# A change to a kernel

A Trainium2 kernel in Tile. Each change is traced through the code before it is run; then its result is given, and at the end why.

## The inputs

From the reference program:

~~~python
kernel_name = 'mk_seq_preln_d2_jaxref_r8_4ccac1'
~~~

The reference program's inputs, by name, type and shape:

~~~text
L0_attn_x: float32 [4, 1024, 128]
L0_attn_cpe1_w: float32 [128, 1, 3]
L0_attn_cpe1_b: float32 [128]
L0_attn_norm1_g: float32 [128]
L0_attn_norm1_b: float32 [128]
L0_attn_in_w: float32 [128, 128]
L0_attn_in_b: float32 [128]
L0_attn_actp_w: float32 [128, 128]
L0_attn_actp_b: float32 [128]
L0_attn_dwc_w: float32 [128, 1, 3]
L0_attn_dwc_b: float32 [128]
L0_attn_qk_w: float32 [128, 256]
L0_attn_qk_b: float32 [256]
L0_attn_lepe_w: float32 [128, 1, 3]
L0_attn_lepe_b: float32 [128]
L0_attn_out_w: float32 [128, 128]
L0_attn_out_b: float32 [128]
L0_attn_cpe2_w: float32 [128, 1, 3]
L0_attn_cpe2_b: float32 [128]
L0_attn_norm2_g: float32 [128]
L0_attn_norm2_b: float32 [128]
L0_attn_fc1_w: float32 [128, 512]
L0_attn_fc1_b: float32 [512]
L0_attn_fc2_w: float32 [512, 128]
L0_attn_fc2_b: float32 [128]
L0_ffn_centroids: float32 [64, 128]
L0_ffn_expert_biases: float32 [64]
L0_ffn_Ws_up: float32 [128, 64]
L0_ffn_Ws_down: float32 [64, 128]
L0_ffn_W_up: float32 [64, 128, 64]
L0_ffn_W_down: float32 [64, 64, 128]
L1_attn_Wq: float32 [128, 128]
L1_attn_Wk: float32 [128, 128]
L1_attn_Wv: float32 [128, 128]
L1_attn_Wo: float32 [128, 128]
L1_attn_bo: float32 [128]
L1_ffn_centroids: float32 [8, 128]
L1_ffn_ln_g: float32 [128]
L1_ffn_ln_b: float32 [128]
L1_ffn_w1: float32 [8, 128, 512]
L1_ffn_b1: float32 [8, 512]
L1_ffn_w2: float32 [8, 512, 128]
L1_ffn_b2: float32 [8, 128]
~~~

## The kernel

This version passes the check below. Parts that the changes do not touch are left out, as marked.

~~~python
from contextlib import ExitStack
import numpy as np
import ml_dtypes
import concourse.bacc as _bacc
import concourse.bass as bass
import concourse.tile as _tile
from concourse import mybir
from concourse.bass_utils import run_bass_kernel_spmd as _run
F32 = mybir.dt.float32
BF = mybir.dt.bfloat16
U32 = mybir.dt.uint32
AF = mybir.ActivationFunctionType
ALU = mybir.AluOpType
AX = mybir.AxisListType
PSUM = bass.MemoryType.PSUM
B, N, C, H, HD = 4, 1024, 128, 16, 8
T = B * N
NT = N // 128
EPS = 1e-5
NEG = -1e30
ECOLS = 8192
POLY = (-0.037, 0.481, -2.3, 4.917, -1.791)
VEC = ["cpe1_0", "cpe1_1", "cpe1_2", "cpe1_b", "dwc_0", "dwc_1", "dwc_2", "dwc_b",
# ... lines 24 to 26 left out
VI = {k: i for i, k in enumerate(VEC)}
WM = {}
# ... lines 29 to 33 left out
WMN = _o
ROWS = ["k_b", "fc2_b", "bo"] + [f"b2_{e}" for e in range(8)]
class Alloc:
    def __init__(self, pool):
        self.pool = pool
        self.n = 0
    def __call__(self, shape, dt=F32, tag=None, bufs=None):
        self.n += 1
        kw = {} if bufs is None else {"bufs": bufs}
        return self.pool.tile(list(shape), dt, tag=tag or f"u{self.n}", name=f"{tag or 'u'}_{self.n}", **kw)
class K:
    def __init__(self, tc, a, ctx):
        self.tc, self.a, self.nc = tc, a, tc.nc
        self.sb = Alloc(ctx.enter_context(tc.tile_pool(name="sb", bufs=1)))
        self.ps = Alloc(ctx.enter_context(tc.tile_pool(name="ps", bufs=1, space=PSUM)))
        self.dr = Alloc(ctx.enter_context(tc.tile_pool(name="dr", bufs=1, space=bass.MemoryType.DRAM)))
    def consts(self):
        nc, sb, a = self.nc, self.sb, self.a
        self.xv = a["x"].rearrange("(t p) c -> p t c", p=128)
        self.X = {}
# ... lines 54 to 57 left out
        self.rows = sb([128, 3 * C], F32, tag="rows")
        D = nc.sync.dma_start
        D(out=self.ident, in_=a["ident"])
        D(out=self.vec, in_=a["vec"])
        nq = WM["Wq"][0]
        D(out=self.wm[:, :nq], in_=a["wm"][:, :nq])
        D(out=self.rows, in_=a["rows"][0:3].rearrange("r c -> (r c)").partition_broadcast(128))
        self.rope = sb([128, 2, 128], F32, tag="rope")
        D(out=self.rope, in_=a["rope"])
        self.hm = sb([128, 128 + 16], F32, tag="hm")
        D(out=self.hm, in_=a["hm"])
        D(out=self.wm[:, nq:], in_=a["wm"][:, nq:])
        self.identb = sb([128, 128], BF, tag="identb")
        D(out=self.identb, in_=a["identb"])
        self.masks = sb([128, 2, 128], BF, tag="masks")
        D(out=self.masks, in_=a["masks"])
        self.eb = sb([128, 64], F32, tag="eb")
        D(out=self.eb, in_=a["eb"].partition_broadcast(128))
        self.wsd = sb([64, 128], F32, tag="wsd")
        D(out=self.wsd, in_=a["wsd"])
# ... lines 78 to 92 left out
    def att_consts(self):
        nc = self.nc
        one = self.E[0:3, :N // 2].bitcast(BF)
        nc.gpsimd.memset(one, 1.0)
        for t in self.va:
            nc.gpsimd.memset(t[:, :, :, 8:9], 1.0)
        for t in self.qst + self.q2st:
            nc.gpsimd.memset(t, 0.0)
        for r in range(2):
            nc.gpsimd.memset(self.kst[r * 64 + 32:r * 64 + 64], 0.0)
            nc.sync.dma_start(out=self.kst[r * 64 + 48:r * 64 + 51], in_=one.unsqueeze(1).broadcast_to([3, 8, N]))
    def load_x(self, b):
        self.X[b] = self.sb([128, NT, C], F32, tag="X", bufs=3)
        self.nc.sync.dma_start(out=self.X[b], in_=self.xv[:, b * NT:(b + 1) * NT])
    def v(self, name):
        return self.vec[:, VI[name]:VI[name] + 1]
    def w(self, name, lo=0, n=None):
        o, m = WM[name]
        return self.wm[:, o + lo:o + lo + (n or m)]
    def row(self, name):
        i = ROWS.index(name)
        return self.rows[:, i * C:(i + 1) * C]
    def ln_stats(self, src, n, tag):
        nc = self.nc
        st = self.sb([128, n, 6], F32, tag=tag + "st", bufs=2)
        mv = self.sb([128, n, 2], F32, tag=tag + "mv", bufs=2)
        for i in range(n):
            nc.vector.bn_stats(st[:, i], src[i])
            nc.vector.bn_aggr(mv[:, i], st[:, i])
        rs = self.sb([128, n], F32, tag=tag + "rs", bufs=2)
        nc.gpsimd.tensor_scalar(rs, mv[:, :, 1], EPS, None, op0=ALU.add)
        nc.gpsimd.tensor_tensor(rs, rs, self.mhalf[:, :n], op=ALU.pow)
        return mv, rs
    def norm_T(self, src, n, tag, evac):
        nc = self.nc
        mv, rs = self.ln_stats(src, n, tag)
        for i0 in range(0, n, 4):
            p = self.ps([128, 512], F32, tag="mm", bufs=2)
            for i in range(i0, i0 + 4):
                y = self.sb([128, 128], F32, tag="lny", bufs=3)
                nc.vector.tensor_scalar(y, src[i], mv[:, i, 0:1], rs[:, i:i + 1], op0=ALU.subtract, op1=ALU.mult)
                nc.tensor.transpose(p[:, (i - i0) * 128:(i - i0 + 1) * 128], y, self.ident)
            evac(p, i0)
    def conv(self, out, src, name, scale=None, bias=None, lo=0, n=N):
        nc = self.nc
        o = out[:, lo:lo + n]
        s1 = scale if scale is not None else self.v(name + "_1")
        if bias is None:
            nc.vector.tensor_scalar(o, src[:, 1 + lo:1 + lo + n], s1, None, op0=ALU.mult)
        else:
            nc.vector.tensor_scalar(o, src[:, 1 + lo:1 + lo + n], s1, bias, op0=ALU.mult, op1=ALU.add)
        nc.vector.scalar_tensor_tensor(o, src[:, lo:lo + n], self.v(name + "_0"), o, op0=ALU.mult, op1=ALU.add)
        nc.vector.scalar_tensor_tensor(o, src[:, 2 + lo:2 + lo + n], self.v(name + "_2"), o, op0=ALU.mult, op1=ALU.add)
    def padded(self, tag):
        t = self.sb([128, N + 2], F32, tag=tag)
        self.nc.gpsimd.memset(t[:, 0:1], 0.0)
        self.nc.gpsimd.memset(t[:, N + 1:N + 2], 0.0)
        return t
    SETS = {"A": "natural_log_exp_and_others", "B": "exp_and_others", "G": "gelu_and_others", "T": "gelu_apprx_tanh_and_others"}
    def after(self, later, earlier):
        self.tc.add_manual_dep(later, earlier.name, mybir.DependencyInfo(mybir.DependencyClass.NoSync, mybir.DependencyReason.DATA),
                               reason="activation table order")
    def table(self, t):
        if self.tab == t:
            return
        p = self.nc.scalar.preload_act_table_set(self.SETS[t]).ins
        for i in self.bound + (self.exps_open if t in "GT" else []):
            self.after(p, i)
        if t in "GT":
            self.exps_open = []
        if self.pre is not None:
            self.after(p, self.pre)
        self.bound = []
        if self.tab in (None, "G"):
            self.pre_e = p
        self.tab, self.pre = t, p
    def act(self, kind, *args, **kw):
        i = self.nc.scalar.activation(*args, **kw).ins
        if kind == "E":
            assert self.tab in ("A", "B")
            self.exps_open.append(i)
            self.after(i, self.pre_e)
        else:
            assert self.tab == kind, (self.tab, kind)
            self.bound.append(i)
            self.after(i, self.pre)
    def mm(self, shape=(128, 512), dt=F32):
        return self.ps(list(shape), dt, tag="mm", bufs=2)
    def silu(self, out, u, u_sc, bias, t):
        nc = self.nc
        self.act('B', t, u, AF.Tanh, bias=u_sc, scale=0.5)
        nc.vector.tensor_scalar(out, u, bias, 0.5, op0=ALU.add, op1=ALU.mult)
        nc.vector.scalar_tensor_tensor(out, t, 1.0, out, op0=ALU.add, op1=ALU.mult)
    def mlla(self, b):
        nc, sb = self.nc, self.sb
        mm = self.mm
        V = nc.vector
        halves = ((0, 512), (512, 512))
        yield "A", 1
        X = self.X[b]
# ... lines 193 to 197 left out
        x1 = sb([128, N], F32, tag="x1")
# ... lines 199 to 212 left out
        for lo, n in halves:
# ... lines 214 to 217 left out
        for lo, n in halves:
# ... lines 219 to 221 left out
            t = sb([128, 512], F32, tag="el", bufs=2)
# ... lines 223 to 227 left out
        for lo, n in halves:
            yield "B", 1
            t = sb([128, 512], F32, tag="el", bufs=2)
# ... lines 231 to 250 left out
            e = sb([128, 512], F32, tag="el", bufs=2)
# ... lines 252 to 271 left out
        for lo, n in halves:
# ... lines 273 to 275 left out
            e = sb([128, 512], F32, tag="el", bufs=2)
# ... lines 277 to 292 left out
        for h, (lo, n) in enumerate(halves):
# ... lines 294 to 307 left out
        for lo, n in halves:
# ... lines 309 to 313 left out
        x3 = sb([128, N], F32, tag="x1")
# ... lines 315 to 329 left out
        for h, (lo, n) in enumerate(halves):
# ... lines 331 to 344 left out
    def router(self, b, c):
        nc, sb = self.nc, self.sb
        V = nc.vector
        yield "A", 1
        X = self.X[b]
# ... lines 350 to 360 left out
        V.tensor_tensor(bi, ap, self.eb.unsqueeze(1).broadcast_to([128, 4, 64]), op=ALU.add)
        self.act('E', sg, ap, AF.Exp, scale=-1.0)
        V.tensor_scalar(sg, sg, 1.0, None, op0=ALU.add)
# ... lines 364 to 368 left out
        V.tensor_tensor(rp, rp, bi, op=ALU.not_equal)
        V.tensor_tensor(sg, sg, rp, op=ALU.mult)
        sm = sb([128, 4], F32, tag="r_sm")
        V.tensor_reduce(sm, sg, axis=AX.X, op=ALU.add)
        V.tensor_scalar(sm, sm, 1e-8, None, op0=ALU.add)
        V.reciprocal(sm, sm)
        V.scalar_tensor_tensor(sg, sg, 0.5, sm.unsqueeze(2).broadcast_to([128, 4, 64]), op0=ALU.mult, op1=ALU.mult)
        yield "A", 1
        tp = self.mm((64, 512))
        for i in range(4):
            nc.tensor.transpose(tp[:, i * 128:(i + 1) * 128], sg[:, i], self.ident)
        cw = sb([64, 512], F32, tag="el", bufs=2)
# ... lines 381 to 383 left out
    def experts(self, b, c):
        nc, sb, ps = self.nc, self.sb, self.ps
        cwd = self.cwd[c]
        wr = hd = None
        for p in range(33):
            yield "B", 2
            if p == 0:
                xf = self.xf[c]
                acc = ps([128, 512], F32, tag="acc")
                if b == 0:
                    E = self.E
# ... lines 395 to 401 left out
                    cwr = [sb([128, N], F32, tag=t) for t in ("x1", "act", "kt")]
# ... lines 403 to 416 left out
            t = sb([128, 512], F32, tag="el", bufs=2) if b else sb([128, 1024], F32, tag="L", bufs=2)[:, :512]
# ... lines 418 to 427 left out
        y = sb([128, 512], F32, tag="el", bufs=2)
# ... lines 429 to 434 left out
    def moe(self, b):
        self.xf = {}
        yield from self.router(b, 0)
        yield from self.router(b, 1)
        yield from self.experts(b, 0)
        yield from self.experts(b, 1)
        self.ready = b
    def side(self):
        for b in range(1, B):
            yield from self.moe(b)
            if b + 1 < B:
                self.load_x(b + 1)
                yield from self.mlla(b + 1)
    def parts(self, x, key, lo, n):
        nc, sb = self.nc, self.sb
        G = nc.gpsimd
# ... lines 451 to 457 left out
        runs = ((0, 0, 3), (3, 1, 2), (5, 2, 1)) if key != "k" else ((0, None, 3), (3, None, 2), (5, 0, 1))
        for c, pt, m in runs:
            src = p[:, :m, :n] if pt is None else p[:, pt:pt + 1, :n].broadcast_to([128, m, n])
            nc.sync.dma_start(out=o[:, c:c + m], in_=src)
    def stack(self, dst, key, lo, n):
        v = self.scr[key].rearrange("(t r d) c n -> r (d c) t n", t=8, r=2)
        for r in range(2):
            d = dst[r * 64:r * 64 + 48]
            self.nc.sync.dma_start(out=d if key == "k" else d[:, :, r], in_=v[r, :, :, lo:lo + n])
    def att_proj(self, b):
        nc, sb = self.nc, self.sb
        X = self.X[b]
        self.qf = sb([128, N], F32, tag="qf")
        for h in range(2):
            lo = h * 512
            xa = sb([128, 512], F32, tag="xa", bufs=2)
            self.norm_T([X[:, h * 4 + i] for i in range(4)], 4, "ln", lambda p, i0: nc.scalar.copy(xa, p))
            p = self.mm()
            nc.tensor.matmul(p, lhsT=self.w("Wk"), rhs=xa, start=True, stop=True)
            kf = sb([128, 512], F32, tag="kf")
            nc.scalar.mul(kf, p, float(1.0 / np.sqrt(HD)))
            self.parts(kf, "k", lo, 512)
            p = self.mm()
            nc.tensor.matmul(p, lhsT=self.w("Wq"), rhs=xa, start=True, stop=True)
            nc.scalar.copy(self.qf[:, lo:lo + 512], p)
            self.parts(self.qf[:, lo:lo + 512], "q", lo, 512)
            p = self.mm((128, 4, H, 8))
            for i in range(4):
                nc.tensor.matmul(p[:, i].rearrange("p h d -> p (h d)"), lhsT=xa[:, i * 128:(i + 1) * 128],
                                 rhs=self.w("Wv"), start=True, stop=True)
            nc.vector.tensor_copy(self.va[b % 2][:, h * 4:h * 4 + 4, :, 0:8], p)
    def fill(self, ib, hp, off):
        nc, ps = self.nc, self.ps
        n = 128 * (ib + 1)
        qs = self.qst[ib // 2 % 2]
        qsl = slice(ib % 2 * 128, ib % 2 * 128 + 128)
        if n <= 512:
            t = ps([128, 2, 512], F32, tag="big", bufs=2)
            S = [t[:, 0, :n], t[:, 1, :n]]
        else:
            S = [ps([128, 1024], F32, tag="big", bufs=2)[:, :n] for _ in range(2)]
# ... lines 499 to 506 left out
        for r in range(2):
            h = 2 * hp + r
            nc.vector.tensor_scalar(self.E[:, off + r * n:off + (r + 1) * n], S[r], 1.0, None, op0=ALU.mult, op1=ALU.max,
                                    accum_out=st["m"][:, h:h + 1])
        nc.gpsimd.tensor_scalar(st["nm"][:, 2 * hp:2 * hp + 2], st["m"][:, 2 * hp:2 * hp + 2], -1.0, 0.0, op0=ALU.mult, op1=ALU.add)
    def exps(self, ib, hp, off):
        n = 128 * (ib + 1)
        st = self.st[ib]
        for r in range(2):
            h = 2 * hp + r
            e = self.E[:, off + r * n:off + (r + 1) * n]
            self.act('E', e, e, AF.Exp, bias=st["nm"][:, h:h + 1], accum_out=st["Z"][:, h:h + 1])
        self.nc.gpsimd.tensor_scalar(st["Zs"][:, 2 * hp:2 * hp + 2], st["Z"][:, 2 * hp:2 * hp + 2], 1e-9, 0.0, op0=ALU.mult, op1=ALU.add)
    def lns(self, ib, hp, off):
        n = 128 * (ib + 1)
        st = self.st[ib]
        for r in range(2):
            h = 2 * hp + r
            e = self.E[:, off + r * n:off + (r + 1) * n]
            L = self.sb([128, 1024], F32, tag="L", bufs=2)[:, :n]
            self.act('A', L, e, AF.Ln, bias=st["Zs"][:, h:h + 1])
            self.nc.vector.tensor_tensor_reduce(L, e, L, 1.0, 0.0, op0=ALU.mult, op1=ALU.add, accum_out=st["A"][:, h:h + 1])
    def stats(self, ib):
        self.st[ib] = {k: self.sb([128, H], F32, tag="st" + k, bufs=3) for k in ("m", "nm", "Z", "Zs", "A")}
    def entropy(self, ib):
        nc, sb = self.nc, self.sb
        st = self.st[ib]
        V, G = nc.vector, nc.gpsimd
        isl = slice(ib * 128, ib * 128 + 128)
        rz, Hh, pl, be = (sb([128, H], F32, tag=f"s{i}", bufs=2) for i in range(4))
        V.reciprocal(rz, st["Z"])
        self.act('A', Hh, st["Z"], AF.Ln)
        V.tensor_tensor(rz, st["A"], rz, op=ALU.mult)
        V.tensor_tensor(Hh, Hh, rz, op=ALU.subtract)
        V.tensor_scalar(pl, Hh, POLY[0], POLY[1], op0=ALU.mult, op1=ALU.add)
        V.tensor_tensor(pl, pl, Hh, op=ALU.mult)
        V.scalar_tensor_tensor(pl, pl, POLY[2], Hh, op0=ALU.add, op1=ALU.mult)
        V.scalar_tensor_tensor(pl, pl, POLY[3], Hh, op0=ALU.add, op1=ALU.mult)
        V.tensor_scalar(be, Hh, 0.5, None, op0=ALU.is_gt)
        V.scalar_tensor_tensor(pl, pl, POLY[4], be, op0=ALU.add, op1=ALU.mult)
        V.tensor_scalar(be, pl, 1.0, None, op0=ALU.max)
        bmb = sb([128, 2, 3, 8], BF, tag="s5", bufs=2)
        r0 = sb([128, 2, 8], F32, tag="s6", bufs=2)
        G.tensor_tensor(r0, be.rearrange("p (t r) -> p r t", r=2), st["nm"].rearrange("p (t r) -> p r t", r=2), op=ALU.mult)
        G.tensor_copy(bmb[:, :, 0], r0)
        G.tensor_tensor(r0, r0, bmb[:, :, 0], op=ALU.subtract)
        G.tensor_copy(bmb[:, :, 1], r0)
        G.tensor_tensor(bmb[:, :, 2], r0, bmb[:, :, 1], op=ALU.subtract)
        pb = self.big()
        tp = pb[:48, 512:576].bitcast(BF)
        nc.tensor.transpose(tp, bmb.rearrange("p r a t -> p (r a t)"), self.identb)
        ts = sb([48, 128], BF, tag="s7", bufs=2)
        V.tensor_copy(ts, tp)
        nc.sync.dma_start(out=self.bms.rearrange("r a t n -> (r a t) n")[:, isl], in_=ts)
        bb = sb([128, H, 8], F32, tag="s8")
        G.tensor_copy(bb, be.unsqueeze(2).broadcast_to([128, H, 8]))
        bp = pb[:, :128]
        nc.tensor.transpose(bp, bb.rearrange("p h d -> p (h d)"), self.ident)
        q2 = sb([128, 128], F32, tag="s8")
        V.tensor_tensor(q2, self.qf[:, isl], bp, op=ALU.mult)
        self.parts(q2, "Q", ib * 128, 128)
        if ib % 2 == 0:
            qt = ib // 2
            d = self.q2st[qt % 2]
            self.stack(d, "Q", qt * 256, 256)
            for r in range(2):
                nc.sync.dma_start(out=d[r * 64 + 48:r * 64 + 51, :, r], in_=self.bms[r, :, :, qt * 256:qt * 256 + 256])
    def p2(self, b, qt, g, jb):
        nc, sb, ps = self.nc, self.sb, self.ps
        nj = 2 * qt + 2
        if jb == 0:
            if g == 0:
                self.ots = sb([128, 4, 256], F32, tag="ots")
            self.ot = ps([128, 256], F32, tag="ot")
            nc.tensor.matmul(self.ot, lhsT=self.masks[0:1, 1, :], rhs=self.masks[0:1].rearrange("p a n -> p (a n)"), start=True, stop=False)
        ot = self.ot
        i0 = max(0, 128 * jb - 256 * qt)
        diag = jb >= 2 * qt
        q2 = self.q2st[qt % 2]
        S = ps([128, 2, 2, 256], F32, tag="big", bufs=2)
# ... lines 587 to 591 left out
        if diag:
            for r in range(2):
                nc.tensor.matmul(S[:, r, :, i0:i0 + 128], lhsT=self.identb,
                                 rhs=self.masks[:, 1:2].broadcast_to([128, 2, 128]), start=False, stop=True)
        pt = sb([128, 1024], F32, tag="PT", bufs=2).rearrange("p (r k n) -> p r k n", r=2, k=2)
        self.act('E', pt[:, :, :, i0:], S[:, :, :, i0:], AF.Exp)
        for k in range(2):
            for r in range(2):
                hq = 2 * k + r
                nc.tensor.matmul(ot[hq * 32:hq * 32 + 9, i0:], lhsT=self.va[b % 2][:, jb, 4 * g + hq],
                                 rhs=pt[:, r, k, i0:], start=False, stop=(jb == nj - 1))
        if jb == nj - 1:
            nc.vector.tensor_copy(self.ots[:, g], ot)
            if g == 3:
                self.p2_out(b, qt)
    def big(self):
        return self.ps([128, 1024], F32, tag="big", bufs=2)
    def p2_out(self, b, qt):
        nc, sb = self.nc, self.sb
        tm = self.big().rearrange("p (i g h d) -> p i g h d", i=2, g=4, h=4)
        for i in range(2):
            for g in range(4):
                nc.tensor.transpose(tm[:, i, g].rearrange("p h d -> p (h d)"), self.ots[:, g, i * 128:i * 128 + 128], self.ident)
        rz = sb([128, 2, 16, 1], F32, tag="rz")
        tv = tm.rearrange("p i g h d -> p i (g h) d")
        nc.vector.reciprocal(rz, tv[:, :, :, 8:9])
        on = sb([128, 2, 16, 8], F32, tag="on")
        nc.vector.tensor_tensor(on, tv[:, :, :, 0:8], rz.broadcast_to([128, 2, 16, 8]), op=ALU.mult)
        p = self.big()
        for i in range(2):
            nc.tensor.transpose(p[:, i * 128:i * 128 + 128], on[:, i].rearrange("p h d -> p (h d)"), self.ident)
        onT = sb([128, 256], F32, tag="on")
        nc.scalar.copy(onT, p[:, :256])
        p = self.big()
        for i in range(2):
            nc.tensor.matmul(p[:, i * 128:i * 128 + 128], lhsT=onT[:, i * 128:i * 128 + 128], rhs=self.w("Wo"), start=True, stop=True)
        xs = self.X[b][:, qt * 2:qt * 2 + 2]
        nc.vector.tensor_tensor(xs, xs, p[:, :256].rearrange("p (i c) -> p i c", i=2), op=ALU.add)
    def dump(self, b):
        self.nc.sync.dma_start(out=self.a["out"].rearrange("(t p) c -> p t c", p=128)[:, b * NT:(b + 1) * NT], in_=self.X[b])
    def tail_setup(self):
        self.base = self.dr([T, 2 * C], F32, tag="base")
        self.sc = self.sb([128, 8, T // 128], F32, tag="sc")
    def tail_consts(self):
        nc, sb = self.nc, self.sb
        D = nc.sync.dma_start
        self.tri = sb([128, 128], BF, tag="r1s")
        D(out=self.tri, in_=self.a["tri"])
        self.oneb = sb([128, 128], BF, tag="z")
        nc.gpsimd.memset(self.oneb, 1.0)
        self.b2r = sb([128, 8, C], F32, tag="kt")
        D(out=self.b2r, in_=self.a["rows"][3:11].partition_broadcast(128))
        self.cst = sb([128, 6, 15], F32, tag="hm")
        D(out=self.cst, in_=self.a["cst"].rearrange("a b -> (a b)").partition_broadcast(128).rearrange("p (a b) -> p a b", a=6))
        self.iob = sb([128, 128 + 4], BF, tag="rope")
        D(out=self.iob, in_=self.a["iob"].partition_broadcast(128))
        self.tp = sb([128, 32, 2], BF, tag="rows")
        D(out=self.tp, in_=self.a["tp"])
    def tail_pre(self, b):
        nc, sb = self.nc, self.sb
        X = self.X[b]
        for h in range(2):
            t0 = b * NT + h * 4
            bt = sb([128, 4, 256], F32, tag="L", bufs=2)
            mv, rs = self.ln_stats([X[:, h * 4 + i] for i in range(4)], 4, "ln")
            for i in range(4):
                nc.vector.tensor_scalar(bt[:, i, :128], X[:, h * 4 + i], mv[:, i, 0:1], rs[:, i:i + 1], op0=ALU.subtract, op1=ALU.mult)
            mv, rs = self.ln_stats([bt[:, i, :128] for i in range(4)], 4, "ln")
            p = self.big()
            for i in range(4):
                n0 = bt[:, i, 128:]
                nc.vector.tensor_scalar(n0, bt[:, i, :128], mv[:, i, 0:1], rs[:, i:i + 1], op0=ALU.subtract, op1=ALU.mult)
                nc.tensor.transpose(p[:, i * 128:(i + 1) * 128], n0, self.ident)
            nc.gpsimd.tensor_tensor(bt[:, :, :128], bt[:, :, :128], X[:, h * 4:h * 4 + 4], op=ALU.add)
            nc.sync.dma_start(out=self.base.rearrange("(t p) c -> p t c", p=128)[:, t0:t0 + 4], in_=bt)
            nT = sb([128, 512], F32, tag="xa", bufs=2)
            nc.vector.tensor_scalar(nT, p[:, :512], self.v("lng"), self.v("lnb"), op0=ALU.mult, op1=ALU.add)
            s = p[:, 512:544].rearrange("p (t e) -> p t e", t=4)
            for i in range(4):
                nc.tensor.matmul(s[:, i], lhsT=nT[:, i * 128:(i + 1) * 128], rhs=self.w("cent2"), start=True, stop=True)
            nc.vector.tensor_copy(self.sc[:, :, t0:t0 + 4], s.rearrange("p t e -> p e t"))
    def tail(self):
        nc, sb, ps = self.nc, self.sb, self.ps
        V = nc.vector
        nt = T // 128
        self.tail_consts()
        sc = self.sc
        mm2 = sb([128, 16], F32, tag="t_mm")
        V.tensor_reduce(mm2[:, :8], sc, axis=AX.X, op=ALU.max)
        V.tensor_reduce(mm2[:, 8:], sc, axis=AX.X, op=ALU.min)
        V.tensor_scalar(mm2[:, 8:], mm2[:, 8:], -1.0, None, op0=ALU.mult)
        p = ps([16, 128], F32, tag="mm", bufs=2)
        nc.tensor.transpose(p, mm2, self.ident)
        m1 = sb([16, 1], F32, tag="t_m1")
        V.tensor_reduce(m1, p, axis=AX.X, op=ALU.max)
        dg = sb([16, 16 + 128], F32, tag="t_dg")
        V.tensor_scalar(dg[:, :16], self.ident[:16, :16], m1, None, op0=ALU.mult)
        V.memset(dg[:, 16:], 1.0)
        p = ps([128, 16], F32, tag="mm", bufs=2)
        nc.tensor.matmul(p, lhsT=dg[:, 16:], rhs=dg[:, :16], start=True, stop=True)
        V.tensor_copy(mm2, p)
        rg = sb([128, 8], F32, tag="t_rg")
        V.tensor_tensor(rg, mm2[:, :8], mm2[:, 8:], op=ALU.add)
        V.tensor_scalar(rg, rg, 1e-30, None, op0=ALU.max)
        V.reciprocal(rg, rg)
        V.tensor_scalar(rg, rg, float(2 ** 24 - 128), None, op0=ALU.mult)
        V.tensor_tensor(sc, sc, mm2[:, 8:].unsqueeze(2).broadcast_to([128, 8, nt]), op=ALU.add)
        V.tensor_tensor(sc, sc, rg.unsqueeze(2).broadcast_to([128, 8, nt]), op=ALU.mult)
        ki = sb([128, 8, nt], mybir.dt.int32, tag="on")
        V.tensor_scalar(ki, sc, 32.0, None, op0=ALU.add)
        V.tensor_copy(sc, ki)
        tk = sb([128, nt], F32, tag="t_tk")
        V.memset(tk, 0.0)
        yield
        for e in range(8):
            sel = sb([128, nt], BF, tag="t_sel", bufs=2)
            if e < 7:
                ke = sb([128, nt], F32, tag="t_ke", bufs=2)
                V.scalar_tensor_tensor(ke, tk, -float(2 ** 26), sc[:, e], op0=ALU.mult, op1=ALU.add)
                b = sb([128, 1], F32, tag="t_b", bufs=2)
                V.memset(b, 0.0)
                for j in range(6):
                    step = float(16 ** (5 - j))
                    cm = sb([128, 2048], BF, tag="PT", bufs=2)[:, :15 * nt].rearrange("p (a t) -> p a t", a=15)
                    V.scalar_tensor_tensor(cm, ke.unsqueeze(1).broadcast_to([128, 15, nt]), b,
                                           self.cst[:, j].unsqueeze(2).broadcast_to([128, 15, nt]), op0=ALU.subtract, op1=ALU.is_ge)
                    cn = sb([128, 15], BF, tag="t_cn", bufs=2)
                    with nc.allow_low_precision("counts up to 32"):
                        V.tensor_reduce(cn, cm, axis=AX.X, op=ALU.add)
                    p = ps([128, 15], F32, tag="mm", bufs=2)
                    nc.tensor.matmul(p, lhsT=self.oneb, rhs=cn, start=True, stop=True)
                    m = sb([128, 16], F32, tag="t_m", bufs=2)
                    V.tensor_scalar(m[:, :15], p, 512.0, 0.0, op0=ALU.is_ge, op1=ALU.add, accum_out=m[:, 15:16])
                    b2 = sb([128, 1], F32, tag="t_b", bufs=2)
                    V.scalar_tensor_tensor(b2, m[:, 15:16], step, b, op0=ALU.mult, op1=ALU.add)
                    b = b2
                    yield
                gt = sb([128, nt], BF, tag="t_gt", bufs=2)
                eq = sb([128, nt], BF, tag="t_eq", bufs=2)
                cg = sb([128, 1], F32, tag="t_cg", bufs=2)
                V.tensor_scalar(eq, ke, b, None, op0=ALU.is_equal)
                V.tensor_scalar(gt, ke, b, 0.0, op0=ALU.is_gt, op1=ALU.add, accum_out=cg)
                ex = sb([128, nt], F32, tag="t_ex", bufs=2)
                exb = sb([128, nt], BF, tag="t_exb", bufs=2)
                V.tensor_tensor_scan(ex, eq, eq, 0.0, op0=ALU.add, op1=ALU.bypass)
                V.scalar_tensor_tensor(exb, ex, cg, eq, op0=ALU.add, op1=ALU.subtract)
                p = ps([128, nt], F32, tag="mm", bufs=2)
                nc.tensor.matmul(p, lhsT=self.tri, rhs=eq, start=True, stop=False)
                nc.tensor.matmul(p, lhsT=self.oneb, rhs=exb, start=False, stop=True)
                V.scalar_tensor_tensor(eq, p, 512.0, eq, op0=ALU.is_lt, op1=ALU.mult)
                V.tensor_tensor(sel, eq, gt, op=ALU.add)
                V.tensor_tensor(tk, tk, sel, op=ALU.add)
            else:
                V.tensor_scalar(sel, tk, -1.0, 1.0, op0=ALU.mult, op1=ALU.add)
            yield
            ex = sb([128, nt], F32, tag="t_ex", bufs=2)
            exb = sb([128, nt], BF, tag="t_exb", bufs=2)
            V.tensor_tensor_scan(ex, sel, sel, 0.0, op0=ALU.add, op1=ALU.bypass)
            V.tensor_tensor(exb, ex, sel, op=ALU.subtract)
            p = ps([128, nt], F32, tag="mm", bufs=2)
            nc.tensor.matmul(p, lhsT=self.tri, rhs=sel, start=True, stop=False)
            nc.tensor.matmul(p, lhsT=self.oneb, rhs=exb, start=False, stop=True)
            pos = sb([128, nt], F32, tag="t_pos", bufs=2)
            r = sb([128, nt], F32, tag="t_r", bufs=2)
            q = sb([128, nt], F32, tag="t_q", bufs=2)
            V.tensor_copy(pos, p)
            V.tensor_scalar(r, pos, 128.0, None, op0=ALU.is_ge)
            V.scalar_tensor_tensor(r, pos, 256.0, r, op0=ALU.is_ge, op1=ALU.add)
            V.scalar_tensor_tensor(r, pos, 384.0, r, op0=ALU.is_ge, op1=ALU.add)
            V.scalar_tensor_tensor(q, r, -128.0, pos, op0=ALU.mult, op1=ALU.add)
            rh = sb([128, nt, 4], BF, tag="t_rh", bufs=2)
            V.tensor_tensor(rh, r.unsqueeze(2).broadcast_to([128, nt, 4]), self.iob[:, 128:].unsqueeze(1).broadcast_to([128, nt, 4]), op=ALU.is_equal)
            V.tensor_tensor(rh, rh, sel.unsqueeze(2).broadcast_to([128, nt, 4]), op=ALU.mult)
            vv = sb([128, nt, 2, 4], BF, tag="t_vv", bufs=2)
            for i in range(2):
                V.tensor_tensor(vv[:, :, i], rh, self.tp[:, :, i].unsqueeze(2).broadcast_to([128, nt, 4]), op=ALU.mult)
            p = ps([128, 8], F32, tag="mm", bufs=2)
            for t in range(nt):
                oh = sb([128, 128], BF, tag="lny", bufs=3)
                V.tensor_scalar(oh, self.iob[:, :128], q[:, t:t + 1], None, op0=ALU.is_equal)
                nc.tensor.matmul(p, lhsT=oh, rhs=vv[:, t].rearrange("p a b -> p (a b)"), start=(t == 0), stop=(t == nt - 1))
            lo = sb([128, 4], F32, tag="t_lo", bufs=2)
            V.tensor_copy(lo, p[:, 4:8])
            ix = sb([128, 4], U32, tag="t_ix", bufs=2)
            V.scalar_tensor_tensor(ix, p[:, 0:4], 128.0, lo, op0=ALU.mult, op1=ALU.add)
            yield
            wt = sb([128, N + 2], F32, tag=("padA", "padB")[e % 2])
            w1, w2 = wt[:, :512], wt[:, 512:1024]
            nc.sync.dma_start(out=w1, in_=self.a["w1"][e])
            nc.sync.dma_start(out=w2, in_=self.a["w2"][e])
            g = sb([128, 4, 2 * C], F32, tag="x1")
            for i in range(4):
                nc.gpsimd.indirect_dma_start(out=g[:, i], out_offset=None, in_=self.base,
                                             in_offset=bass.IndirectOffsetOnAxis(ap=ix[:, i:i + 1], axis=0))
            p = ps([128, 512], F32, tag="mm", bufs=2)
            for i in range(4):
                nc.tensor.transpose(p[:, i * 128:(i + 1) * 128], g[:, i, C:], self.ident)
            nT = sb([128, 512], F32, tag="tm", bufs=2)
            V.tensor_scalar(nT, p, self.v("lng"), self.v("lnb"), op0=ALU.mult, op1=ALU.add)
            V.tensor_tensor(g[:, :, :C], g[:, :, :C], self.b2r[:, e].unsqueeze(1).broadcast_to([128, 4, C]), op=ALU.add)
            hd = sb([128, 4, 512], F32, tag="hd")
            for c in range(4):
                p = ps([128, 512], F32, tag="mm", bufs=2)
                nc.tensor.matmul(p, lhsT=w1[:, c * 128:(c + 1) * 128], rhs=nT, start=True, stop=True)
                self.act('T', hd[:, c], p, AF.Gelu_apprx_tanh, bias=self.v(f"b1_{e * 4 + c}"))
                yield
            p = ps([128, 4, 128], F32, tag="mm", bufs=2)
            for i in range(4):
                for c in range(4):
                    nc.tensor.matmul(p[:, i], lhsT=hd[:, c, i * 128:(i + 1) * 128], rhs=w2[:, c * 128:(c + 1) * 128],
                                     start=(c == 0), stop=(c == 3))
            o = sb([128, 4, C], F32, tag="act")
            V.tensor_tensor(o, g[:, :, :C], p, op=ALU.add)
            for i in range(4):
                nc.gpsimd.indirect_dma_start(out=self.a["out"], out_offset=bass.IndirectOffsetOnAxis(ap=ix[:, i:i + 1], axis=0),
                                             in_=o[:, i], in_offset=None)
            yield
class Side:
    def __init__(self, gen):
        self.g = gen
        self.next = next(gen, None)
        self.done = 0.0
    def step(self):
        c = self.next[1]
        self.next = next(self.g, None)
        self.done += c
        return c
    @property
    def kind(self):
        return self.next[0] if self.next else None
SIDE_TOTAL = (206.0, 206.0, 150.0, 0.0)
def build(tc, a, upto=4):
    with ExitStack() as ctx:
# ... lines 825 to 833 left out
        while pro.kind:
            table("G" if pro.kind == "G" else "B")
            pro.step()
        k.load_x(1)
        s0, s1 = Side(k.moe(0)), Side(k.mlla(1))
        while s0.kind or s1.kind:
            p = s1 if s1.kind and (not s0.kind or s1.done * 2.2 < s0.done - 6) else s0
            table("G" if p.kind == "G" else "B")
            p.step()
        k.att_consts()
        if upto == 4:
            k.tail_setup()
        side = Side(k.side())
        def side_run(budget, kinds="AB"):
            while budget > 0 and side.kind and side.kind in kinds:
                if side.kind in "BG":
                    table(side.kind)
                budget -= side.step()
            return budget
        def drain(b):
            while k.ready < b and side.kind:
                if side.kind in "BG" or k.tab == "G":
                    table("G" if side.kind == "G" else "B")
                side.step()
        p2q, fresh = [], []
        k.st = {}
        first = True
        for b in range(B):
            drain(b)
            side.done = 0.0
            k.att_proj(b)
            k.stack(k.qst[(NT // 2 - 1) % 2], "q", N - 256, 256)
            for u in p2q + fresh:
                k.p2(*u)
            p2q, fresh = [], []
            k.stack(k.kst, "k", 0, N)
            for i in range(NT):
                nc.gpsimd.tensor_tensor(k.X[b][:, i], k.X[b][:, i], k.row("bo"), op=ALU.add)
            chunks, cur, off = [], [], 0
            for ib in range(NT - 1, -1, -1):
# ... lines 874 to 882 left out
            for ci, ch in enumerate(chunks):
# ... lines 884 to 890 left out
                S = max(len(take), 12)
# ... lines 892 to 895 left out
                for s in range(S):
                    f = (s + 1) / S
                    while fi < len(ch) and fi < len(ch) * min(1.0, 1.25 * f + 0.1):
                        ib, hp, off = ch[fi]
                        if ib // 2 == loaded and ib % 2 and hp == 0 and loaded:
                            loaded -= 1
                            k.stack(k.qst[loaded % 2], "q", loaded * 256, 256)
                        if hp == 0:
                            k.stats(ib)
# ... lines 905 to 932 left out
            if upto == 3 and b:
                k.dump(b - 1)
        for u in p2q + fresh:
            k.p2(*u)
        if upto == 3:
            k.dump(B - 1)
            return
        k.tail_pre(B - 1)
        table("T")
        for _ in k.tail():
            pass
def pack(d):
    f = np.float32
    g = lambda n: np.asarray(d[n])
    m = lambda n: g("L0_attn_" + n)
    o = {}
    o["x"] = g("L0_attn_x").reshape(T, C)
    cols = {}
    for nm in ("cpe1", "dwc", "lepe", "cpe2"):
        for t in range(3):
            cols[f"{nm}_{t}"] = m(nm + "_w")[:, 0, t]
        cols[nm + "_b"] = m(nm + "_b")
    cols.update(n1g=m("norm1_g"), n1b=m("norm1_b"), n2g=m("norm2_g"), n2b=m("norm2_b"), in_b=m("in_b"), actp_b=m("actp_b"),
                q_b=m("qk_b")[:C], out_b=m("out_b"))
    cols.update(lng=g("L1_ffn_ln_g"), lnb=g("L1_ffn_ln_b"))
    for e in range(8):
        for c in range(4):
            cols[f"b1_{e * 4 + c}"] = g("L1_ffn_b1")[e, c * 128:(c + 1) * 128]
    for c in range(4):
        cols[f"fc1_b{c}"] = m("fc1_b")[c * 128:(c + 1) * 128]
    o["vec"] = np.stack([cols[k] for k in VEC], axis=1)
    ws = dict(actp=m("actp_w"), q=m("qk_w")[:, :C], k=m("qk_w")[:, C:], out=m("out_w"), fc1=m("fc1_w"),
              fc2=m("fc2_w").reshape(4, 128, C).transpose(1, 0, 2).reshape(128, 512),
              Wq=g("L1_attn_Wq").T, Wk=g("L1_attn_Wk").T, Wv=g("L1_attn_Wv").T, Wo=g("L1_attn_Wo").T,
              cent=g("L0_ffn_centroids").T, Wsu=g("L0_ffn_Ws_up"), cent2=g("L1_ffn_centroids").T)
    ws["in"] = m("in_w")
    o["wm"] = np.concatenate([ws[k] for k in WM], axis=1)
    o["rows"] = np.concatenate([np.stack([m("qk_b")[C:], m("fc2_b"), g("L1_attn_bo")]), g("L1_ffn_b2")])
    o["ident"] = np.eye(128, dtype=f)
    o["identb"] = np.eye(128, dtype=ml_dtypes.bfloat16)
    i = np.arange(128)
    mk = np.zeros((128, 2, 128), f)
    mk[:, 0] = np.where(i[None, :] > i[:, None], NEG, 0)
    mk[:, 1] = np.where(i[:, None] > i[None, :], NEG, 0)
    o["masks"] = mk.astype(ml_dtypes.bfloat16)
    sel = np.zeros((3, 32, 16, 2, 64), f)
    for p in range(16):
        for e in range(2):
            sel[:, 2 * p + e, p, e] = 1
    o["sel"] = sel.reshape(96, 2048).astype(ml_dtypes.bfloat16)
    th = f(1.0) / np.power(f(10000.0), np.arange(64, dtype=f) / f(64)).astype(f)
    R = np.zeros((128, 128), f)
    for k in range(64):
        c, s = np.cos(th[k]), np.sin(th[k])
        R[2 * k, 2 * k], R[2 * k, 2 * k + 1], R[2 * k + 1, 2 * k], R[2 * k + 1, 2 * k + 1] = c, -s, s, c
    o["rope"] = np.stack([R.T, R], axis=1)
    hh = i // HD
    o["hm"] = np.concatenate([(hh[:, None] == hh[None, :]), (hh[:, None] == np.arange(16)[None, :])], axis=1).astype(f)
    o["eb"] = g("L0_ffn_expert_biases")
    up = g("L0_ffn_W_up").reshape(32, 2, C, 64).transpose(0, 2, 1, 3).reshape(32, C, 128)
    o["wpair"] = np.concatenate([up, g("L0_ffn_W_down").reshape(32, 128, C)], axis=2).reshape(16, 2, 128, 256).transpose(0, 2, 1, 3)
    o["w1"] = g("L1_ffn_w1")
    o["w2"] = g("L1_ffn_w2").reshape(8, 4, 128, C).transpose(0, 2, 1, 3).reshape(8, 128, 512)
    bf = ml_dtypes.bfloat16
    o["tri"] = (i[:, None] < i[None, :]).astype(bf)
    o["cst"] = np.array([[c * 16 ** (5 - j) for c in range(1, 16)] for j in range(6)], f)
    o["iob"] = np.concatenate([i, np.arange(4)]).astype(bf)
    o["tp"] = np.stack([np.broadcast_to(np.arange(32), (128, 32)), np.broadcast_to(i[:, None], (128, 32))], axis=2).astype(bf)
    o["wsd"] = g("L0_ffn_Ws_down")
    return {k: np.ascontiguousarray(v) for k, v in o.items()}
def kernel(**inputs):
    ins = pack(inputs)
    nc = _bacc.Bacc("TRN2", target_bir_lowering=False, num_devices=1)
    a = {k: nc.dram_tensor(k, v.shape, mybir.dt.from_np(v.dtype), kind="ExternalInput").ap() for k, v in ins.items()}
    out = nc.dram_tensor("out_0_dram", (T, C), F32, kind="ExternalOutput")
    a["out"] = out.ap()
    with _tile.TileContext(nc, schedule_with_timeline_sim=True) as tc:
        build(tc, a)
    r = _run(nc, [ins], core_ids=[0])
    return r.results[0]["out_0_dram"].reshape(B, N, C)
~~~

## The check

Each version is built for the chip and then run in the instruction-level simulator with its race detector on. The run must end, and the outputs must be finite and agree with the reference within bounds. A version can fail by a data race, a semaphore race, a deadlock, NaN or inf, wrong values, a read of memory that it has not written, or a refusal by the build. The simulator fills memory that was never written with NaN and refuses most reads of bytes that still belong to an earlier tile. Tile gives a tile its slot at its first write; tiles of one tag take their slots in the order in which the code first writes them, while other ready work may be reordered; a deadlock over slots is found when the kernel is built.

## Change 1, to the kernel above

~~~diff
--- before.py
+++ after.py
@@ -641,12 +641,18 @@
         nc.gpsimd.memset(self.oneb, 1.0)
         self.b2r = sb([128, 8, C], F32, tag="kt")
         D(out=self.b2r, in_=self.a["rows"][3:11].partition_broadcast(128))
-        self.cst = sb([128, 6, 15], F32, tag="hm")
-        D(out=self.cst, in_=self.a["cst"].rearrange("a b -> (a b)").partition_broadcast(128).rearrange("p (a b) -> p a b", a=6))
-        self.iob = sb([128, 128 + 4], BF, tag="rope")
-        D(out=self.iob, in_=self.a["iob"].partition_broadcast(128))
-        self.tp = sb([128, 32, 2], BF, tag="rows")
-        D(out=self.tp, in_=self.a["tp"])
+        t = sb([128, 256], F32, tag="rope")
+        self.cst, self.iq, self.ir, self.idx = t[:, :96].rearrange("p (a b) -> p a b", a=6), t[:, 96:128], t[:, 128:144], t[:, 144:176]
+        D(out=t[:, :176], in_=self.a["cst"])
+        self.selc = sb([128, 384], F32, tag="rows")[:32, :224]
+        D(out=self.selc, in_=self.a["selc"])
+        self.steps = sb([128, 144], F32, tag="hm")[:, :112].rearrange("p (a b) -> p a b", a=7)
+        for j in range(6):
+            nc.gpsimd.memset(self.steps[:, j, :15], float(16 ** (5 - j)))
+        nc.gpsimd.memset(self.steps[:, 0, 15:16], 0.0)
+        self.cn = [sb([128, 16], BF, tag=f"t_cn{i}") for i in range(2)]
+        for c in self.cn:
+            nc.gpsimd.memset(c, 4.0)
     def tail_pre(self, b):
         nc, sb = self.nc, self.sb
         X = self.X[b]
@@ -672,22 +678,23 @@
             nc.vector.tensor_copy(self.sc[:, :, t0:t0 + 4], s.rearrange("p t e -> p e t"))
     def tail(self):
         nc, sb, ps = self.nc, self.sb, self.ps
-        V = nc.vector
+        V, G = nc.vector, nc.gpsimd
         nt = T // 128
         self.tail_consts()
         sc = self.sc
+        acc = lambda r, n: ps([128, 512], F32, tag="acc")[:r, :n]
         mm2 = sb([128, 16], F32, tag="t_mm")
         V.tensor_reduce(mm2[:, :8], sc, axis=AX.X, op=ALU.max)
         V.tensor_reduce(mm2[:, 8:], sc, axis=AX.X, op=ALU.min)
         V.tensor_scalar(mm2[:, 8:], mm2[:, 8:], -1.0, None, op0=ALU.mult)
-        p = ps([16, 128], F32, tag="mm", bufs=2)
+        p = acc(16, 128)
         nc.tensor.transpose(p, mm2, self.ident)
         m1 = sb([16, 1], F32, tag="t_m1")
         V.tensor_reduce(m1, p, axis=AX.X, op=ALU.max)
-        dg = sb([16, 16 + 128], F32, tag="t_dg")
+        dg = sb([128, 256], F32, tag="on")[:16, :144]
         V.tensor_scalar(dg[:, :16], self.ident[:16, :16], m1, None, op0=ALU.mult)
         V.memset(dg[:, 16:], 1.0)
-        p = ps([128, 16], F32, tag="mm", bufs=2)
+        p = acc(128, 16)
         nc.tensor.matmul(p, lhsT=dg[:, 16:], rhs=dg[:, :16], start=True, stop=True)
         V.tensor_copy(mm2, p)
         rg = sb([128, 8], F32, tag="t_rg")
@@ -702,30 +709,23 @@
         V.tensor_copy(sc, ki)
         tk = sb([128, nt], F32, tag="t_tk")
         V.memset(tk, 0.0)
-        yield
         for e in range(8):
             sel = sb([128, nt], BF, tag="t_sel", bufs=2)
             if e < 7:
                 ke = sb([128, nt], F32, tag="t_ke", bufs=2)
                 V.scalar_tensor_tensor(ke, tk, -float(2 ** 26), sc[:, e], op0=ALU.mult, op1=ALU.add)
-                b = sb([128, 1], F32, tag="t_b", bufs=2)
-                V.memset(b, 0.0)
                 for j in range(6):
-                    step = float(16 ** (5 - j))
                     cm = sb([128, 2048], BF, tag="PT", bufs=2)[:, :15 * nt].rearrange("p (a t) -> p a t", a=15)
-                    V.scalar_tensor_tensor(cm, ke.unsqueeze(1).broadcast_to([128, 15, nt]), b,
-                                           self.cst[:, j].unsqueeze(2).broadcast_to([128, 15, nt]), op0=ALU.subtract, op1=ALU.is_ge)
-                    cn = sb([128, 15], BF, tag="t_cn", bufs=2)
+                    V.scalar_tensor_tensor(cm, ke.unsqueeze(1).broadcast_to([128, 15, nt]), self.steps[:, j, 15:16],
+                                           self.cst[:, j, :15].unsqueeze(2).broadcast_to([128, 15, nt]), op0=ALU.subtract, op1=ALU.is_ge)
+                    cn = self.cn[j % 2]
                     with nc.allow_low_precision("counts up to 32"):
-                        V.tensor_reduce(cn, cm, axis=AX.X, op=ALU.add)
-                    p = ps([128, 15], F32, tag="mm", bufs=2)
+                        V.tensor_reduce(cn[:, :15], cm, axis=AX.X, op=ALU.add)
+                    p = acc(128, 16)
                     nc.tensor.matmul(p, lhsT=self.oneb, rhs=cn, start=True, stop=True)
                     m = sb([128, 16], F32, tag="t_m", bufs=2)
-                    V.tensor_scalar(m[:, :15], p, 512.0, 0.0, op0=ALU.is_ge, op1=ALU.add, accum_out=m[:, 15:16])
-                    b2 = sb([128, 1], F32, tag="t_b", bufs=2)
-                    V.scalar_tensor_tensor(b2, m[:, 15:16], step, b, op0=ALU.mult, op1=ALU.add)
-                    b = b2
-                    yield
+                    V.scalar_tensor_tensor(m, p, 512.0, self.steps[:, j], op0=ALU.is_ge, op1=ALU.mult, accum_out=self.steps[:, j + 1, 15:16])
+                b = self.steps[:, 6, 15:16]
                 gt = sb([128, nt], BF, tag="t_gt", bufs=2)
                 eq = sb([128, nt], BF, tag="t_eq", bufs=2)
                 cg = sb([128, 1], F32, tag="t_cg", bufs=2)
@@ -735,7 +735,7 @@
                 exb = sb([128, nt], BF, tag="t_exb", bufs=2)
                 V.tensor_tensor_scan(ex, eq, eq, 0.0, op0=ALU.add, op1=ALU.bypass)
                 V.scalar_tensor_tensor(exb, ex, cg, eq, op0=ALU.add, op1=ALU.subtract)
-                p = ps([128, nt], F32, tag="mm", bufs=2)
+                p = acc(128, nt)
                 nc.tensor.matmul(p, lhsT=self.tri, rhs=eq, start=True, stop=False)
                 nc.tensor.matmul(p, lhsT=self.oneb, rhs=exb, start=False, stop=True)
                 V.scalar_tensor_tensor(eq, p, 512.0, eq, op0=ALU.is_lt, op1=ALU.mult)
@@ -743,69 +743,64 @@
                 V.tensor_tensor(tk, tk, sel, op=ALU.add)
             else:
                 V.tensor_scalar(sel, tk, -1.0, 1.0, op0=ALU.mult, op1=ALU.add)
-            yield
             ex = sb([128, nt], F32, tag="t_ex", bufs=2)
             exb = sb([128, nt], BF, tag="t_exb", bufs=2)
             V.tensor_tensor_scan(ex, sel, sel, 0.0, op0=ALU.add, op1=ALU.bypass)
             V.tensor_tensor(exb, ex, sel, op=ALU.subtract)
-            p = ps([128, nt], F32, tag="mm", bufs=2)
+            p = ps([128, 256], F32, tag="ot")[:, :nt]
             nc.tensor.matmul(p, lhsT=self.tri, rhs=sel, start=True, stop=False)
             nc.tensor.matmul(p, lhsT=self.oneb, rhs=exb, start=False, stop=True)
             pos = sb([128, nt], F32, tag="t_pos", bufs=2)
             r = sb([128, nt], F32, tag="t_r", bufs=2)
             q = sb([128, nt], F32, tag="t_q", bufs=2)
-            V.tensor_copy(pos, p)
-            V.tensor_scalar(r, pos, 128.0, None, op0=ALU.is_ge)
-            V.scalar_tensor_tensor(r, pos, 256.0, r, op0=ALU.is_ge, op1=ALU.add)
-            V.scalar_tensor_tensor(r, pos, 384.0, r, op0=ALU.is_ge, op1=ALU.add)
-            V.scalar_tensor_tensor(q, r, -128.0, pos, op0=ALU.mult, op1=ALU.add)
-            rh = sb([128, nt, 4], BF, tag="t_rh", bufs=2)
-            V.tensor_tensor(rh, r.unsqueeze(2).broadcast_to([128, nt, 4]), self.iob[:, 128:].unsqueeze(1).broadcast_to([128, nt, 4]), op=ALU.is_equal)
-            V.tensor_tensor(rh, rh, sel.unsqueeze(2).broadcast_to([128, nt, 4]), op=ALU.mult)
-            vv = sb([128, nt, 2, 4], BF, tag="t_vv", bufs=2)
-            for i in range(2):
-                V.tensor_tensor(vv[:, :, i], rh, self.tp[:, :, i].unsqueeze(2).broadcast_to([128, nt, 4]), op=ALU.mult)
-            p = ps([128, 8], F32, tag="mm", bufs=2)
+            V.scalar_tensor_tensor(pos, sel, -1024.0, p, op0=ALU.mult, op1=ALU.add)
+            V.tensor_scalar(r, pos, 1.0 / 32, 31.515625, op0=ALU.mult, op1=ALU.add)
+            V.tensor_scalar(r, r, float(2 ** 23), float(2 ** 23), op0=ALU.add, op1=ALU.subtract)
+            V.scalar_tensor_tensor(q, r, -32.0, pos, op0=ALU.mult, op1=ALU.add)
+            oh = sb([128, 1024], F32, tag="L", bufs=2).rearrange("p (t q) -> p t q", t=nt)
+            rh = sb([128, 512], F32, tag="xa", bufs=2).rearrange("p (t r) -> p t r", t=nt)
+            G.tensor_tensor(rh, r.unsqueeze(2).broadcast_to([128, nt, 16]), self.ir.unsqueeze(1).broadcast_to([128, nt, 16]), op=ALU.is_equal)
+            G.tensor_tensor(oh, q.unsqueeze(2).broadcast_to([128, nt, 32]), self.iq.unsqueeze(1).broadcast_to([128, nt, 32]), op=ALU.is_equal)
+            G.tensor_tensor(rh, rh, self.idx.unsqueeze(2).broadcast_to([128, nt, 16]), op=ALU.mult)
+            p = ps([128, 256], F32, tag="ot")
             for t in range(nt):
-                oh = sb([128, 128], BF, tag="lny", bufs=3)
-                V.tensor_scalar(oh, self.iob[:, :128], q[:, t:t + 1], None, op0=ALU.is_equal)
-                nc.tensor.matmul(p, lhsT=oh, rhs=vv[:, t].rearrange("p a b -> p (a b)"), start=(t == 0), stop=(t == nt - 1))
-            lo = sb([128, 4], F32, tag="t_lo", bufs=2)
-            V.tensor_copy(lo, p[:, 4:8])
+                nc.tensor.matmul(p[:32, :16], lhsT=oh[:, t], rhs=rh[:, t], start=(t == 0), stop=(t == nt - 1))
+            ls = sb([128, 128], F32, tag="s8")[:32, :16]
+            nc.scalar.copy(ls, p[:32, :16])
+            p = ps([128, 256], F32, tag="ot")
+            for c in range(4):
+                nc.tensor.matmul(p[:, :4], lhsT=self.selc[:, 96 - 32 * c:224 - 32 * c], rhs=ls[:, 4 * c:4 * c + 4], start=(c == 0), stop=(c == 3))
             ix = sb([128, 4], U32, tag="t_ix", bufs=2)
-            V.scalar_tensor_tensor(ix, p[:, 0:4], 128.0, lo, op0=ALU.mult, op1=ALU.add)
-            yield
+            V.tensor_copy(ix, p[:, :4])
             wt = sb([128, N + 2], F32, tag=("padA", "padB")[e % 2])
             w1, w2 = wt[:, :512], wt[:, 512:1024]
             nc.sync.dma_start(out=w1, in_=self.a["w1"][e])
             nc.sync.dma_start(out=w2, in_=self.a["w2"][e])
-            g = sb([128, 4, 2 * C], F32, tag="x1")
-            for i in range(4):
-                nc.gpsimd.indirect_dma_start(out=g[:, i], out_offset=None, in_=self.base,
-                                             in_offset=bass.IndirectOffsetOnAxis(ap=ix[:, i:i + 1], axis=0))
-            p = ps([128, 512], F32, tag="mm", bufs=2)
+            g = sb([128, 4, 2 * C], F32, tag=("x1", "act")[e % 2])
+            for i in range(4):
+                G.indirect_dma_start(out=g[:, i], out_offset=None, in_=self.base,
+                                     in_offset=bass.IndirectOffsetOnAxis(ap=ix[:, i:i + 1], axis=0))
+            p = self.big()
             for i in range(4):
                 nc.tensor.transpose(p[:, i * 128:(i + 1) * 128], g[:, i, C:], self.ident)
             nT = sb([128, 512], F32, tag="tm", bufs=2)
-            V.tensor_scalar(nT, p, self.v("lng"), self.v("lnb"), op0=ALU.mult, op1=ALU.add)
-            V.tensor_tensor(g[:, :, :C], g[:, :, :C], self.b2r[:, e].unsqueeze(1).broadcast_to([128, 4, C]), op=ALU.add)
+            nc.scalar.activation(nT, p[:, :512], AF.Identity, bias=self.v("lnb"), scale=self.v("lng"))
+            G.tensor_tensor(g[:, :, :C], g[:, :, :C], self.b2r[:, e].unsqueeze(1).broadcast_to([128, 4, C]), op=ALU.add)
             hd = sb([128, 4, 512], F32, tag="hd")
             for c in range(4):
-                p = ps([128, 512], F32, tag="mm", bufs=2)
+                p = self.mm()
                 nc.tensor.matmul(p, lhsT=w1[:, c * 128:(c + 1) * 128], rhs=nT, start=True, stop=True)
                 self.act('T', hd[:, c], p, AF.Gelu_apprx_tanh, bias=self.v(f"b1_{e * 4 + c}"))
-                yield
-            p = ps([128, 4, 128], F32, tag="mm", bufs=2)
+            p = self.big()[:, :512].rearrange("p (i c) -> p i c", i=4)
             for i in range(4):
                 for c in range(4):
                     nc.tensor.matmul(p[:, i], lhsT=hd[:, c, i * 128:(i + 1) * 128], rhs=w2[:, c * 128:(c + 1) * 128],
                                      start=(c == 0), stop=(c == 3))
-            o = sb([128, 4, C], F32, tag="act")
+            o = sb([128, 4, C], F32, tag="el", bufs=2)
             V.tensor_tensor(o, g[:, :, :C], p, op=ALU.add)
             for i in range(4):
-                nc.gpsimd.indirect_dma_start(out=self.a["out"], out_offset=bass.IndirectOffsetOnAxis(ap=ix[:, i:i + 1], axis=0),
-                                             in_=o[:, i], in_offset=None)
-            yield
+                G.indirect_dma_start(out=self.a["out"], out_offset=bass.IndirectOffsetOnAxis(ap=ix[:, i:i + 1], axis=0),
+                                     in_=o[:, i], in_offset=None)
 class Side:
     def __init__(self, gen):
         self.g = gen
@@ -939,8 +934,7 @@
             return
         k.tail_pre(B - 1)
         table("T")
-        for _ in k.tail():
-            pass
+        k.tail()
 def pack(d):
     f = np.float32
     g = lambda n: np.asarray(d[n])
@@ -975,11 +969,6 @@
     mk[:, 0] = np.where(i[None, :] > i[:, None], NEG, 0)
     mk[:, 1] = np.where(i[:, None] > i[None, :], NEG, 0)
     o["masks"] = mk.astype(ml_dtypes.bfloat16)
-    sel = np.zeros((3, 32, 16, 2, 64), f)
-    for p in range(16):
-        for e in range(2):
-            sel[:, 2 * p + e, p, e] = 1
-    o["sel"] = sel.reshape(96, 2048).astype(ml_dtypes.bfloat16)
     th = f(1.0) / np.power(f(10000.0), np.arange(64, dtype=f) / f(64)).astype(f)
     R = np.zeros((128, 128), f)
     for k in range(64):
@@ -995,9 +984,10 @@
     o["w2"] = g("L1_ffn_w2").reshape(8, 4, 128, C).transpose(0, 2, 1, 3).reshape(8, 128, 512)
     bf = ml_dtypes.bfloat16
     o["tri"] = (i[:, None] < i[None, :]).astype(bf)
-    o["cst"] = np.array([[c * 16 ** (5 - j) for c in range(1, 16)] for j in range(6)], f)
-    o["iob"] = np.concatenate([i, np.arange(4)]).astype(bf)
-    o["tp"] = np.stack([np.broadcast_to(np.arange(32), (128, 32)), np.broadcast_to(i[:, None], (128, 32))], axis=2).astype(bf)
+    cst = np.array([[c * 16 ** (5 - j) for c in range(1, 17)] for j in range(6)], f).reshape(-1)
+    cst = np.broadcast_to(np.concatenate([cst, np.arange(32) - 1024.0, np.arange(16)]), (128, 144))
+    o["cst"] = np.concatenate([cst, 128 * np.arange(32)[None, :] + i[:, None]], axis=1).astype(f)
+    o["selc"] = np.eye(32, 224, 96, dtype=f)
     o["wsd"] = g("L0_ffn_Ws_down")
     return {k: np.ascontiguousarray(v) for k, v in o.items()}
 def kernel(**inputs):
~~~

### Trace

1. Hunks in order.
- `tail_consts`: `cst`, `iq`, `ir`, `idx` become slices of one fp32 [128,256] tile (tag "rope"); new `selc` (tag "rows", 32×224), `steps` (tag "hm", [128,7,16]), two `cn` tiles [128,16] bf16.
- Head of `tail`: two PSUM tiles move from "mm" to "acc"; `dg` moves to tag "on".
- Digit search: the base lives in `steps[:, j, 15]`, written through `accum_out`; PSUM from "acc"; yields removed.
- Tie count: PSUM from "acc".
- Position part: PSUM from "ot"; `pos`, `r`, `q` recomputed; `oh` (tag "L") and `rh` (tag "xa") built on GpSimd with `is_equal`; fp32 one-hot matmuls; `ls` (tag "s8"); `selc` matmuls; `ix` by copy.
- Expert part: `g` alternates "x1"/"act"; PSUM from `big()` and `mm()`; `nT` by ScalarE Identity; bias add on GpSimd; `o` to "el".
- `build`: `k.tail()` called plainly.
- `pack`: `sel`, `iob`, `tp` removed; `cst` is [128,176]; `selc` added.

2. Removed inputs. Does anything still read `a["sel"]`? No printed line does; consts, router and experts are partly left out, so a use there cannot be seen. `iob` and `tp` were read only in replaced lines. Every `yield` in `tail` is removed, so `k.tail()` traces the body.

3. Constants written before read. `D(out=t[:, :176], ...)` covers 96 + 32 + 16 + 32 = 176 columns, matching `pack`. `steps[:, j, :15]` is set for j = 0..5 and `steps[:, 0, 15]` is 0. Trip j reads all of `steps[:, j]` and writes `steps[:, j+1, 15]`: trip 0 writes row 1, trip 3 row 4, trip 5 row 6. Row 6 is read only at column 15, by `b`. Largest index is 6·16+15 = 111 < 112. `steps[:, 0, 15]` is never overwritten, so each expert starts from 0. `cn[:, 15]` keeps 4.0, since the reduce writes `cn[:, :15]`. No unwritten byte is read.

4. Digit arithmetic. Column 15 of `p` is 128·4 = 512, so `is_ge 512` gives 1 and passes the old base through; the other columns give step·(count ≥ 512). The sum is base + digit·step, at most 2^24 − 1, exact in fp32. This assumes that `accum_out` on `scalar_tensor_tensor` sums and starts from zero. The Trainium skill does not say; the form is new to this kernel and stays open. One PSUM input only, which is legal.

5. PSUM slots. "acc" has one slot: transpose, then `tensor_reduce` into `m1`, then the next tile's matmul, which needs `dg` and so `m1`. Each tile's reader precedes the next tile's first write. "ot" has one slot, three tiles per expert: read by `pos`, by `nc.scalar.copy(ls, ...)`, by `tensor_copy(ix, ...)` in chain order. The third tile's matmuls read `ls` in SBUF, not the second tile. Sizes 512 and 256 columns equal the existing tags, so the bank count does not grow. No cycle.

6. SBUF tags. `dg` and `ki` share "on" with one slot: `dg` is last read by the broadcast matmul, and `ki` is written after `mm2`, which follows that matmul. `g` of expert e ("x1" or "act") is last read by `V.tensor_tensor(o, ...)` before expert e+2 gathers. `o` in "el" is released by the four scatters. "rows" was [128,384] fp32, "rope" [128,256], "hm" [128,144]: same sizes. "L", "xa", "PT", "el" keep `bufs=2`. Growth is a few tens of bytes, and `t_dg`, `t_rh`, `t_vv` go away.

7. Positions. A selected token at position P has `pos` = P − 1024. Then `r` = P/32 − 32 + 31.515625 = P/32 − 0.484375. P = 0: −0.484375 + 2^23 lies just under 2^23, where the fp32 spacing is 0.5. It rounds to 2^23 − 0.5 (distance 0.016), so `r` = −0.5, not 0. P = 7: −0.265625 is nearer −0.5 (0.234) than 0, so −0.5 again. P = 8: −0.234375 rounds to 0. P = 31: 0.484 rounds to 0. P = 32: 0.516 rounds to 1. P = 511: 15.484 rounds to 15. So P = 0..7 get `r` = −0.5, match no `ir`, and their `rh` rows are zero. Those eight list entries become index 0: eight tokens per expert are never scattered, and row 0 is written with duplicates. Every token is selected by exactly one expert, so 64 rows of `out` stay unwritten, apart from row 0. The output holds NaN or stale fill there. This follows if the ALU rounds to fp32 between `op0` and `op1`, which the idiom itself needs. Unselected tokens have `r` = P/32 + 31.5 > 15 and match nothing.

8. Gather matmuls. `lhsT=oh[:, t]` is [128,32], `rhs` [128,16], out [32,16] with `start` on t = 0 only. `selc[k, 96+k]` = 1; the slice from 96 − 32c puts the one at column 32c + k: c = 0 columns 96..223, c = 3 columns 0..127. So `ix[32c+k, i]` = `ls[k, 4c+i]`, a bijection on 512 entries, all 128 partitions written. Indices up to 4095 pass through an fp32 matmul against 0/1 factors; in bounds.

9. Operand legality. GpSimd's new operands `rh`, `oh`, `r`, `q`, `ir`, `iq`, `idx`, `g`, `b2r` are all SBUF. The Identity activation reads PSUM on ScalarE with pointer scale and bias; the Trainium skill's "ScalarE: Activation LUTs" states that identity is in every table set, so the order against set "T" does not matter. Is `is_equal` an allowed op for GpSimd `tensor_tensor` on fp32? The printed GpSimd ops are add, subtract, mult and pow; every comparison ran on VectorE. The Trainium skill does not say. Two such instructions are new, and a refusal here would come at build time. It is an open risk, not a shown fault.

10. Neighbours. The three GpSimd ops chain through `rh`, and Tile tracks that dependency. Scatter duplicates of index 0 fall in column i = 0: P = 0..7 have `q` = P − 1024 + 16 and land as zeros; the vacant entries are `ls[0..7, 0]`, that is `ix[0..7, 0]`, one DMA. The Trainium skill's "DMA: Bandwidth & Descriptors" states that a repeated destination keeps one writer's data; a detector might also report it.

11. Weighing. The certain fault on every schedule is step 7: rows of `out` for the first eight positions of each expert are never written, and unwritten memory is NaN. Ahead of it in time stand two unproven build risks: `is_equal` on GpSimd and `accum_out` on `scalar_tensor_tensor`. Neither is shown by the printed lines. A duplicate-write report in the scatter is possible. The forecast is failure, most likely by NaN rows in the output, with a build refusal second.

Verdict before the run: it produces NaN or inf (chance of passing: 3 in 100).

### Result

The version was refused by the build.

~~~text
AssertionError: tensor_tensor on nc.gpsimd: is_equal with in0 dt.float32, in1 dt.float32 and out dt.float32 has no Pool-engine datapath: with a floating-point out the Pool engine runs only pow, or add, subtract and mult on floating-point inputs (neuron-cc: NCC_IBIR766 "the Pool engine only supports pow/add/subtract/mult for float TensorTensor", or NCC_IXCG966 / NCC_IXCG083 when in0 is a 32- or 64-bit integer); use nc.vector.tensor_tensor
  line 1000, in kernel: build(tc, a)
  line 937, in build: k.tail()
  line 762, in tail: G.tensor_tensor(rh, r.unsqueeze(2).broadcast_to([128, nt, 16]), self.ir.unsqueeze(1).broadcast_to([128, nt, 16]), op=ALU.is_equal)
~~~

## Trying a fix

Step 9 named it as an open risk: line 762 is the `rh` comparison, a `tensor_tensor` with `is_equal` on float32, which the Pool engine lacks; the `oh` line repeats it. Both belong on VectorE. Step 7's rounding fault stands behind it; offset 3·2^22 keeps fp32 spacing 1 on both sides.

~~~diff
--- before.py
+++ after.py
@@ -756,10 +756,10 @@
             V.scalar_tensor_tensor(pos, sel, -1024.0, p, op0=ALU.mult, op1=ALU.add)
             V.tensor_scalar(r, pos, 1.0 / 32, 31.515625, op0=ALU.mult, op1=ALU.add)
-            V.tensor_scalar(r, r, float(2 ** 23), float(2 ** 23), op0=ALU.add, op1=ALU.subtract)
+            V.tensor_scalar(r, r, float(3 * 2 ** 22), float(3 * 2 ** 22), op0=ALU.add, op1=ALU.subtract)
             V.scalar_tensor_tensor(q, r, -32.0, pos, op0=ALU.mult, op1=ALU.add)
             oh = sb([128, 1024], F32, tag="L", bufs=2).rearrange("p (t q) -> p t q", t=nt)
             rh = sb([128, 512], F32, tag="xa", bufs=2).rearrange("p (t r) -> p t r", t=nt)
-            G.tensor_tensor(rh, r.unsqueeze(2).broadcast_to([128, nt, 16]), self.ir.unsqueeze(1).broadcast_to([128, nt, 16]), op=ALU.is_equal)
-            G.tensor_tensor(oh, q.unsqueeze(2).broadcast_to([128, nt, 32]), self.iq.unsqueeze(1).broadcast_to([128, nt, 32]), op=ALU.is_equal)
+            V.tensor_tensor(rh, r.unsqueeze(2).broadcast_to([128, nt, 16]), self.ir.unsqueeze(1).broadcast_to([128, nt, 16]), op=ALU.is_equal)
+            V.tensor_tensor(oh, q.unsqueeze(2).broadcast_to([128, nt, 32]), self.iq.unsqueeze(1).broadcast_to([128, nt, 32]), op=ALU.is_equal)
             G.tensor_tensor(rh, rh, self.idx.unsqueeze(2).broadcast_to([128, nt, 16]), op=ALU.mult)
             p = ps([128, 256], F32, tag="ot")
~~~

Both comparisons now run on VectorE, as the replaced `rh` line did, and the float `mult` and `add` left on GpSimd are in the message's allowed list. Positions 0 to 7 now round to `r` = 0, and 511 still gives 15. No tile or byte is added. The open risks are `accum_out` on `scalar_tensor_tensor` and any later refusal that the first one hid, so a pass is likely but not sure. Chance of passing: 77 in 100.

The patched version passed the check.

The pass confirms that the build accepts both comparisons on VectorE and that the patched tail gives correct values; it was not run on a chip. The patch cures the fault and gives up only the placing of two comparisons on GpSimd. The offset `3 * 2 ** 22` was never run apart from the move, so that hunk rests on arithmetic. The printed code shows no further place to mend.

## Why change 1 failed

The rule comes from the build's message: a Pool `tensor_tensor` with a floating-point output has only pow, and add, subtract and mult on floating-point inputs. Before the change the `rh` comparison was a `V.tensor_tensor` and the `oh` comparison a `V.tensor_scalar`, so neither met it.

The second fault has its own rule: adding and subtracting a large constant rounds to the nearest integer only where the fp32 spacing is 1. Just below 2^23 it is 0.5, so a negative `r` can keep a half.

On a chip. The build refuses this version, so no program exists and nothing reaches a chip.

The trace in hindsight. Step 9 asked "Is `is_equal` an allowed op for GpSimd `tensor_tensor` on fp32?" and left it as "an open risk, not a shown fault". Step 11 noted that this risk came first in time, yet ranked a build refusal second, so the forecast of NaN was wrong. The printed code gave a strong hint: every printed GpSimd `tensor_tensor` of the passing kernel uses add, subtract, mult or pow, and every printed comparison runs on VectorE. A build refusal precedes any run, so that deserved first place.

Step 4's doubt over `accum_out` on `scalar_tensor_tensor` was no fault: the patched version keeps that line and passes. Step 7's arithmetic holds, but no run shows its outcome. Step 10's "The three GpSimd ops chain through `rh`" is false: only two of them touch `rh`, and the comparison that writes `oh` reads `q` and `iq`. This has no part in the refusal.

To carry over. When a change puts a `tensor_tensor` with a floating-point output on `nc.gpsimd`, check that its op is pow, or is add, subtract or mult on floating-point inputs; a comparison such as `is_equal` with that output is refused by the build, ahead of any fault in values.
